# A change to a kernel

A Trainium2 kernel in raw Bass. Each change is traced through the code before it is run; then its result is given, and at the end why.

## The inputs

From the reference program:

~~~python
kernel_name = 'mk_adaln_d1_jaxref_r8_8dd2cb'
~~~

The reference program's inputs, by name, type and shape:

~~~text
L0_attn_feature: float32 [32, 256, 128]
L0_attn_wq_w: float32 [128, 128]
L0_attn_wq_b: float32 [128]
L0_attn_w2_w: float32 [128]
L0_attn_w2_b: float32 [1]
L0_attn_ln_g: float32 [128]
L0_attn_ln_b: float32 [128]
L0_ffn_router_w: float32 [128, 8]
L0_ffn_router_b: float32 [8]
L0_ffn_W1: float32 [8, 128, 512]
L0_ffn_b1: float32 [8, 512]
L0_ffn_W2: float32 [8, 512, 128]
L0_ffn_b2: float32 [8, 128]
L0_c: float32 [32, 128]
L0_wmod: float32 [128, 768]
~~~

## The kernel

This version passes the check below. Parts that the changes do not touch are left out, as marked.

~~~python
from contextlib import ExitStack
import concourse.bass as bass
from concourse import mybir
F32 = mybir.dt.float32
I32 = mybir.dt.int32
U32 = mybir.dt.uint32
ALU = mybir.AluOpType
ACT = mybir.ActivationFunctionType
AX = mybir.AxisListType
B, T, D = 32, 256, 128
W = 64
TB = 16
NBLK = T // TB
NSLOT = W // TB
G, GB = 4, B // 4
E, F = 8, 512
FC = F // 128
TOK = B * TB
NTOK = B * T
NROWT = NBLK * G
NSCAN = NBLK - NSLOT
LN_EPS = 1e-5
NFIRST = B // 4
MASKED = -1e37
TAKEN = -3e38
Q32 = 32
BY_QUADRANT = [g * GB + b8 for b8 in range(GB) for g in range(G)]
BY_QUADRANT_KEYS = [(g * GB + b8, k) for b8 in range(GB) for k in range(2) for g in range(G)]
CHUNKS = ((0, 6, 56), (6, 4, 42), (10, 3, 32), (13, 3, 32))
TILE0 = [sum(c[2] for c in CHUNKS[:n]) for n in range(len(CHUNKS))]
NTILES = sum(c[2] for c in CHUNKS)
MAXB = max(c[1] for c in CHUNKS)
MAXR = G * MAXB
MAXT = max(c[2] for c in CHUNKS)
RING = 8
LEAD = 5
for _blk0, _nb, _nt in CHUNKS:
    assert _nt >= 2 * G * _nb + E - 1
SEGMENTS = ((0, 3, None, 0, None), (3, 7, 0, 14, None), (7, 10, 1, 14, 0), (10, 12, 2, 16, 1))
TAIL = ((3, 32, (10, 11, 12)),)
TICKS = 21
STEP0 = 2
NEXT_Q = STEP0 + 8
STREAMS = {}
# ... lines 45 to 61 left out
def ring_uses(k, q):
    return (k - q + RING - 1) // RING
OUT, HIDDEN, RELU, OUTPUT, DONE = 1, 2, 3, 4, 5
def packed(k):
    return min(k // 2, 8)
CHUNK_USES = {}
WORD0, PACK = {}, {}
NWORDS = _streams()
def adaln_block_kernel(nc, feature, wq_w, wq_b, w2_w, w2_b, ln_g, ln_b, router_w, router_b,
                       W1, b1, W2, b2, c, wmod, out):
    h2_dram = nc.dram_tensor("h2_dram", [NTOK, D], F32, kind="Internal").ap()
    y_dram = nc.dram_tensor("y_dram", [1 + 2 * NTOK + 128 * NTILES + RING, D], F32, kind="Internal").ap()
    with ExitStack() as ctx:
        def sb(name, shape, dtype=F32):
            return ctx.enter_context(nc.sbuf_tensor(name, shape, dtype))
        def sem(name):
            return ctx.enter_context(nc.semaphore(name))
        ps_h = ctx.enter_context(nc.psum_tensor("ps_h", [128, 2, 512], F32))
        ps_y = ctx.enter_context(nc.psum_tensor("ps_y", [128, 512], F32))
        ps_x = ctx.enter_context(nc.psum_tensor("ps_x", [128, 512], F32))
        ps_wide = ctx.enter_context(nc.psum_tensor("ps_wide", [128, 1024], F32))
        ps_scan = ctx.enter_context(nc.psum_tensor("ps_scan", [128, 512], F32))
        ps_epi = ctx.enter_context(nc.psum_tensor("ps_epi", [128, 512], F32))
        x_sb = sb("x_sb", [128, NBLK, G, D])
        h_T = sb("h_T", [128, NBLK, TOK])
        w1_sb = sb("w1_sb", [128, E, F + FC])
        w2_sb = sb("w2_sb", [128, E, FC, D])
        ring_rows = sb("ring_rows", [128, 2, GB, D])
        ring_T = sb("ring_T", [128, B, W])
        q_blk = sb("q_blk", [128, B, Q32])
        score = sb("score", [128, GB, W])
        prob = score
        o_rows = sb("o_rows", [128, GB, D])
        s_T = sb("s_T", [128, GB, 2, Q32])
        r_pad = sb("r_pad", [128, TB + 1, Q32])
        cross = sb("cross", [128, TB + 1, Q32])
        prod = sb("prod", [128, TB + 1, TB])
        wgt = sb("wgt", [128, TB, TB])
        coef = sb("coef", [128, Q32, Q32])
        v_rows = sb("v_rows", [128, GB, D])
        prob_T = sb("prob_T", [128, GB, 2, Q32])
        mask = sb("mask", [128, NSLOT, W])
        below = sb("below", [128, TB])
        diag = sb("diag", [128, TB])
        unit = sb("unit", [128, 2 * TB - 1])
        ident = sb("ident", [128, 128])
        small = sb("small", [128, 16 * TB])
        m_score, m_old, z_part, z_zero, m_rel = (small[:, 8 * k:8 * k + 8] for k in range(5))
        neg_max = small[:, 64:64 + TB]
        z_new, z_inv = small[:, 136:137], small[:, 144:145]
        tmp_r = sb("tmp_r", [128, TB, GB])
        tmp_d = sb("tmp_d", [128, TB, GB])
        col = sb("col", [128, TB + 1])
        gate_T = sb("gate_T", [128, 512])
# ... lines 116 to 250 left out
        s_sT = sem("s_sT")
# ... lines 252 to 257 left out
        s_o_ps = sem("s_o_ps")
        s_o = sem("s_o")
        s_r_ps = sem("s_r_ps")
        s_r = sem("s_r")
        s_cross = sem("s_cross")
        s_max = sem("s_max")
        s_e = sem("s_e")
        s_prod = sem("s_prod")
        s_sum = sem("s_sum")
        s_zsum = sem("s_zsum")
        s_zinv = sem("s_zinv")
        s_col = sem("s_col")
        s_row = sem("s_row")
        s_coef = sem("s_coef")
        s_v_ps = sem("s_v_ps")
        s_v = sem("s_v")
        s_vT_ps = sem("s_vT_ps")
        s_vT = sem("s_vT")
        s_ring = sem("s_ring")
        s_h2a = sem("s_h2a")
        s_h2r = sem("s_h2r")
        s_h2st = sem("s_h2st")
        s_h2ps = sem("s_h2ps")
        s_h2 = sem("s_h2")
        s_route = sem("s_route")
        s_pick = sem("s_pick")
        s_rank = sem("s_rank")
        s_hi = sem("s_hi")
        s_oh = sem("s_oh")
# ... lines 287 to 302 left out
        def wait_apart(eng, semaphore, value):
            value = value if isinstance(value, int) else eng.snap(value)
            eng.wait_ge(s_const, 1)
            eng.wait_ge(semaphore, value)
        def load_rows(eng, n):
            eng.dma_start(rows_in[n % 4], feature[4 * n:4 * (n + 1)].rearrange("b (h p) d -> p (b h) d", p=128)
                          ).then_inc(s_x2[n % 4], 16)
        def norm_banks(n):
            return (ps_x, ps_y) if n % 2 == 0 else (ps_scan, ps_epi)
        @block.sync
        def _(sp):
# ... lines 314 to 321 left out
            sp.dma_start(w2b_col[:, :], w2_b.rearrange("(d a) -> d a", a=1).to_broadcast([128, 1])
                         ).then_inc(s_attn_w, 16)
            sp.dma_start(lng_bc, ln_g.rearrange("(a d) -> a d", a=1).to_broadcast([128, D])).then_inc(s_attn_w, 16)
            sp.dma_start(lnb_bc, ln_b.rearrange("(a d) -> a d", a=1).to_broadcast([128, D])).then_inc(s_attn_w, 16)
            sp.dma_start(rw_sb[:, :], router_w).then_inc(s_router, 16)
            sp.dma_start(rb_sb[:, :], router_b.rearrange("(a e) -> a e", a=1).to_broadcast([128, E])
# ... lines 328 to 339 left out
            def store_values(s):
                slot = s % NSLOT
                sp.wait_ge(s_v, 2 * s + 2)
                for g in range(G):
                    row = Q32 * g + TB * (slot % 2)
                    sp.dma_start(ring_rows[row:row + TB, slot // 2, :, :],
                                 v_rows[Q32 * g:Q32 * g + TB, :, :]).then_inc(s_ring, 16)
            def store_h2(blk):
                sp.wait_ge(s_h2r, blk + 1)
                sp.dma_start(h2_dram[TOK * blk:TOK * (blk + 1), :].rearrange("(g p) d -> p g d", p=128),
                             h2_row[:, :, :]).then_inc(s_h2st, 16)
            def load_results(blk):
# ... lines 352 to 360 left out
                for k in range(2):
                    rows = 1 + k * NTOK + TOK * blk
                    sp.dma_start(yc[:, b, k, :, :],
                                 y_dram[rows:rows + TOK, :].rearrange("(g p) d -> p g d", p=128)
                                 ).then_inc(s_yc[b], 16)
            def store_result(blk):
                sp.wait_ge(s_res, blk + 1)
                for g in range(G):
                    sp.dma_start(out[GB * g:GB * (g + 1), TB * blk:TB * (blk + 1), :],
                                 yc[:, blk % 2, 0, g, :]).then_inc(s_out[blk % 2], 16)
            for blk in range(NSLOT - 1):
                store_h2(blk)
            for s0, s1, _, _, comb in SEGMENTS:
                for s in range(s0, s1):
                    first = None if comb is None else CHUNKS[comb][0] + 2 * (s - s0)
                    if first is not None:
                        load_results(first)
                        load_results(first + 1)
                        store_result(first)
                    store_h2(s + NSLOT - 1)
                    if first is not None:
                        store_result(first + 1)
                    store_values(s)
            store_h2(NBLK - 1)
            rest = range(TAIL[0][2][0], NBLK)
            for blk in rest[:2]:
                load_results(blk)
            for blk in rest:
                store_result(blk)
                if blk + 2 in rest:
                    load_results(blk + 2)
            sp.wait_ge(s_ring, 16 * G * NSCAN + ROWS0)
            sp.wait_ge(s_h2st, 16 * NBLK + SEED)
            for b in range(2):
# ... lines 395 to 398 left out
        def _(pool):
            n = [0]
            def order(ins):
                ins.then_inc(s_pool, 1)
                n[0] += 1
                pool.wait_ge(s_pool, n[0])
            order(pool.memset(ident[:, :], 0.0))
            order(pool.affine_select(out=ident[:, :], in_=ident[:, :], compare_op=ALU.not_equal, fill=1.0,
                                     base=0, pattern=[[-1, 128]], channel_multiplier=1))
            pool.sem_inc(s_ident, 1)
            order(pool.memset(mask[:, :, :], 0.0))
            order(pool.memset(below[:, :], 1.0))
            order(pool.memset(diag[:, :], 0.0))
            order(pool.memset(unit[:, :], 0.0))
            order(pool.memset(q_blk[:, :, :], 0.0))
            order(pool.memset(r_pad[:, 0:TB, :], 0.0))
            order(pool.memset(r_pad[:, TB, :], 1.0))
            order(pool.memset(coef[:, :, :], 0.0))
            order(pool.memset(eps_t[:, :], LN_EPS))
            order(pool.memset(mhalf[:, :], -0.5))
            order(pool.memset(minus1[:, :], -1.0))
            for e in range(E):
                order(pool.memset(rank_w[:, e:e + 1], float(E - e)))
            for i in range(8):
                order(pool.memset(pow8[:, i:i + 1], float(8 ** i)))
            pool.wait_ge(s_pool, n[0])
            order(pool.memset(unit[:, TB - 1:TB], 1.0))
            for g in range(G):
                rows = slice(Q32 * g, Q32 * (g + 1))
                order(pool.affine_select(out=below[rows, :], in_=below[rows, :], compare_op=ALU.is_gt, fill=0.0,
                                         base=0, pattern=[[-1, TB]], channel_multiplier=1))
                order(pool.affine_select(out=diag[rows, :], in_=diag[rows, :], compare_op=ALU.not_equal, fill=1.0,
                                         base=0, pattern=[[-1, TB]], channel_multiplier=1))
                for q in range(NSLOT):
                    m = mask[rows, q, TB * q:TB * (q + 1)]
                    order(pool.affine_select(out=m, in_=m, compare_op=ALU.is_ge, fill=MASKED,
                                             base=0, pattern=[[1, TB]], channel_multiplier=-1))
# ... lines 436 to 486 left out
            def scatter(key, n):
                _, k, _, tile0, _ = STREAMS[key]
                q = n % k % RING
                pool.wait_ge(s_yo, tile0 + n + 1 + SEED2)
                pool.indirect_dma_start(y_dram, bass.IndirectOffsetOnAxis(give_row[:, tile0 + n:tile0 + n + 1], 0),
                                        y_out[:, q, :], None).then_inc(s_give[q], 16)
            def begin(key):
                pool.wait_ge(s_tabs, STREAMS[key][0] + 1)
                blk0, nb, _ = CHUNKS[STREAMS[key][0]]
                pool.wait_ge(s_h2st, 16 * (blk0 + nb) + SEED)
                for n in range(LEAD):
                    gather(key, n)
            def body(blk, key, it):
                k, times = STREAMS[key][1:3] if key else (0, 0)
                for t in range(TICKS if blk is not None else k + DONE + 1):
                    if blk is not None and t == 1:
                        rstd_of(2 * blk + 1)
                    if blk is not None and t == EPI_NORM - 1:
                        rstd_of(2 * blk + 2)
                    if t < k and it * k + t + LEAD < k * times:
                        gather(key, it * k + t + LEAD)
                    if 0 <= t - DONE < k:
                        scatter(key, it * k + t - DONE)
# ... lines 510 to 522 left out
        def _(act):
# ... lines 524 to 541 left out
            def tanh_values(blk, slot, done):
                wait_apart(act, s_yT, blk + SEED)
                wait_apart(act, s_vT, done)
                act.activation(gate_T[:, :].rearrange("p (b t) -> p b t", t=TB),
                               ring_T[:, :, bass.ds(slot * TB, TB)], ACT.Tanh).then_inc(s_tanh, 1)
            def scale_attn(blk):
                act.wait_ge(s_rs, 2 * blk + 1)
                for g in range(G):
                    m = act.activation(z_sb[:, g, :], ps_epi[:, D * g:D * (g + 1)], ACT.Identity,
                                       scale=rstd[:, g:g + 1], bias=nmr[:, g:g + 1])
                m.then_inc(s_z, 1)
            def normalise(blk, g):
                if g == 0:
                    wait_apart(act, s_rs, 2 * blk + 2)
                act.activation(z_sb[:, g, :], x_sb[:, blk, g, :], ACT.Identity,
                               scale=rstd[:, g:g + 1], bias=nmr[:, g:g + 1]).then_inc(s_xn, 1)
            def h2_cols(blk):
                act.wait_ge(s_h2ps, blk + 1)
                act.activation(h2_T[:, :], ps_epi[:, :], ACT.Copy).then_inc(s_h2, 1)
            def top_exp(blk):
                act.wait_ge(s_rt, blk * N_RT + RT_DTOP)
                act.activation(etop, dtop, ACT.Exp).then_inc(s_etop, 1)
            def queries_out(s):
                act.wait_ge(s_q_ps, s + 1)
                act.activation(q_blk[:, :, 0:TB], ps_scan[:, :].rearrange("p (b t) -> p b t", t=TB), ACT.Identity,
                               scale=w2_col[:, 0:1], bias=wqb_w2[:, 0:1]).then_inc(s_q, 1)
            def window_exp(s):
                act.wait_ge(s_cen, s + 1)
                act.activation(prob[:, :, :], score[:, :, :], ACT.Exp).then_inc(s_p, 1)
            def zero_exp(s):
                act.activation(z_zero, m_old, ACT.Exp, scale=-1.0, bias=w2b_col[:, 0:1]).then_inc(s_ez, 1)
            def old_rows(s):
                act.wait_ge(s_o_ps, s + 1 + SEED)
                act.activation(o_rows[:, :, :], ps_wide[:, :].rearrange("p (b d) -> p b d", d=D),
                               ACT.Copy).then_inc(s_o, 1)
            def values_out(s, half):
                act.wait_ge(s_v_ps, 2 * s + 1 + half)
                if half == 0:
                    act.wait_ge(s_ring, 16 * G * s + ROWS0)
                act.activation(v_rows[:, 4 * half:4 * half + 4, :],
                               ps_wide[:, 512 * half:512 * (half + 1)].rearrange("p (b d) -> p b d", d=D),
                               ACT.Copy).then_inc(s_v, 1)
            def step_exp(s, j):
                act.wait_ge(s_max, s * TB + j + 1)
                act.activation(wgt[:, j, 0:j + 1], cross[:, 0:j + 1, j], ACT.Exp,
                               bias=neg_max[:, j:j + 1]).then_inc(s_e, 1)
            def tile_cols(n, i):
                act.wait_ge(s_xTp, n + i + 1)
                act.wait_ge(s_h1, n + i + 1)
                act.activation(x_T[:, i % 2, :], ps_x[:, 0:128], ACT.Copy).then_inc(s_xT, 1)
            def relu(n, i, f):
                if f == 0:
                    act.wait_ge(s_h1, n + i + 1 + SEED2)
                    act.wait_ge(s_y, n + i + 1)
                m = act.activation(hid[:, i % 2, f, :], ps_h[:, i % 2, 128 * f:128 * (f + 1)], ACT.Relu,
                                   bias=w1_cur[:, i % 3, F + f:F + f + 1])
                if f == FC - 1:
                    m.then_inc(s_hid, 1)
            def tile_out(n, i, used):
                act.wait_ge(s_y, n + i + 1 + SEED2)
                act.wait_ge(s_give[i % RING], 16 * used + 16)
                act.activation(y_out[:, i % RING, :], ps_y[:, 0:128], ACT.Copy).then_inc(s_yo, 1)
            def body(s, blk, done, scan, key, it, n):
                k = STREAMS[key][1] if key else 0
                for t in range(TICKS if blk is not None else k + DONE + 1):
                    if blk is not None and t == 0:
                        tanh_values(blk, blk % NSLOT, done)
                    if scan:
                        if t == 0:
                            window_exp(s)
                            zero_exp(s)
                        if STEP0 <= t < STEP0 + TB:
                            step_exp(s, t - STEP0)
                    i = t - DONE
                    if 0 <= i < k:
                        tile_out(n, i, STREAMS[key][4][i % RING] + it * ring_uses(k, i % RING) + i // RING)
                    if scan:
                        if t == STEP0 + 2:
                            old_rows(s)
                        if t == NEXT_Q:
                            queries_out(s + 1)
                        if t == STEP0 + TB:
                            values_out(s, 0)
                            values_out(s, 1)
                    if blk is not None:
                        if t == 1:
                            scale_attn(blk)
                        if EPI_NORM <= t < EPI_NORM + G:
                            normalise(blk, t - EPI_NORM)
                        if t == EPI_LOGITS:
                            h2_cols(blk)
                        if t == STEP0 + TB:
                            top_exp(blk)
                    if 0 <= t - OUT < k:
                        tile_cols(n, t - OUT)
                    if 0 <= t - RELU < k:
                        for f in range(FC):
                            relu(n, t - RELU, f)
# ... lines 640 to 652 left out
        def _(pe):
# ... lines 654 to 656 left out
            pe.transpose(ps_epi[:, B:B + E * FC], b1_rows, ident[0:E * FC, 0:E * FC])
            pe.transpose(ps_epi[:, 0:B], c_silu, ident[0:B, 0:B]).then_inc(s_ct, 1)
            pe.wait_ge(s_pro, PRO_CT)
            for n, k in enumerate((0, 1)):
# ... lines 661 to 669 left out
            def transpose_groups(dst, src, sem_done):
                for g in range(G):
                    m = pe.transpose(dst[:, 128 * g:128 * (g + 1)], src[:, 128 * g:128 * (g + 1)], ident[:, :])
                m.then_inc(sem_done, 1)
# ... lines 674 to 683 left out
            for half in range(2):
                if half:
                    pe.wait_ge(s_ring, 1)
                else:
                    pe.wait_ge(s_vT, SEED2)
                    pe.wait_ge(s_pro, PRO_GATES)
                for b in range(B):
# ... lines 691 to 694 left out
            def y_to_rows(blk):
                pe.wait_ge(s_yT, blk + 1 + SEED)
                transpose_groups(ps_epi, y_T, s_ytok)
            def h2_to_cols(blk):
                pe.wait_ge(s_h2r, blk + 1)
                for g in range(G):
                    m = pe.transpose(ps_epi[:, 128 * g:128 * (g + 1)], h2_row[:, g, :], ident[:, :])
                m.then_inc(s_h2ps, 1)
            def logits(blk):
                pe.wait_ge(s_h2, blk + 1)
                for g in range(G):
                    m = pe.matmul(ps_epi[:, E * g:E * (g + 1)], h2_T[:, 128 * g:128 * (g + 1)], rw_sb[:, :],
                                  start=True, stop=True)
                m.then_inc(s_lg, 1)
            def queries(s):
                pe.wait_ge(s_r, s * N_R + SEED)
                pe.matmul(ps_scan[:, :], wq_sb[:, :], h_T[:, (s + NSLOT) % NBLK, :], start=True,
                          stop=True).then_inc(s_q_ps, 1)
            def scores(s):
                pe.wait_ge(s_q, s + 1)
                wait_apart(pe, s_vT, 2 * s + SEED2)
                for b in BY_QUADRANT:
                    g, b8 = b // GB, b % GB
                    m = pe.matmul(ps_wide[Q32 * g:Q32 * (g + 1), W * b8:W * (b8 + 1)], q_blk[:, b, :],
                                  ring_T[:, b, :], start=True, stop=True)
                m.then_inc(s_s_ps, 1)
            def cross_scores(s):
                wait_apart(pe, s_sT, s + 1)
                wait_apart(pe, s_pT, s + 1)
                for b, k in BY_QUADRANT_KEYS:
                        g, b8 = b // GB, b % GB
                        quad = slice(Q32 * g, Q32 * (g + 1))
                        m = pe.matmul(ps_scan[quad, TB * b8:TB * (b8 + 1)], s_T[quad, b8, k, :],
                                      prob_T[quad, b8, k, 0:TB], start=(k == 0), stop=(k == 1))
                m.then_inc(s_r_ps, 1)
            def weigh_old(s):
                for b, k in BY_QUADRANT_KEYS:
                        g, b8 = b // GB, b % GB
                        quad = slice(Q32 * g, Q32 * (g + 1))
                        m = pe.matmul(ps_wide[quad, D * b8:D * (b8 + 1)], prob_T[quad, b8, k, :],
                                      ring_rows[quad, k, b8, :], start=(k == 0), stop=(k == 1))
                m.then_inc(s_o_ps, 1)
            def values(s, half):
                wait_apart(pe, s_coef, s + 1)
                pe.wait_ge(s_o, s + 1)
                for b8 in range(4 * half, 4 * half + 4):
                    for g in range(G):
                        rows = slice(Q32 * g, Q32 * g + TB)
                        m = pe.matmul(ps_wide[Q32 * g:Q32 * (g + 1), D * b8:D * (b8 + 1)], coef[rows, :, b8],
                                      o_rows[rows, b8, :], start=True, stop=True)
                m.then_inc(s_v_ps, 1)
            def values_to_cols(s, half):
                pe.wait_ge(s_v, 2 * s + 1 + half)
                for b8 in range(4 * half, 4 * half + 4):
                    m = pe.transpose(ps_wide[:, 128 * b8:128 * (b8 + 1)], v_rows[:, b8, :], ident[:, :])
                m.then_inc(s_vT_ps, 1)
            def route(n):
                blk0, nb, nt = CHUNKS[n]
                t0, nr = G * blk0, G * nb
                pe.wait_ge(s_pick, n + 1)
                pe.matmul(ps_epi[:, 0:E * nr], lower[:, :], pick[:, 0:nr, :], start=True, stop=True)
                pe.matmul(ps_epi[:, 256:256 + E * nr], ones[:, :], pick[:, 0:nr, :], start=True,
                          stop=True).then_inc(s_rank, 1)
                for m in range(2 * t0, 2 * (t0 + nr)):
                    q, c, r = m // 4, m // 2 % 2, m % 2
                    pe.wait_ge(s_oh, q + 1)
                    pe.matmul(ps_epi[:, 0:nt], oh_lo[q % 2][:, c, r, :], oh_hi[q % 2][:, c, r, 0:nt],
                              start=(m == 2 * t0), stop=(m == 2 * (t0 + nr) - 1)).then_inc(s_tab, 1)
                pe.wait_ge(s_tabs, n + 1)
            def tile_transpose(n, i, used):
                pe.wait_ge(s_xg[i % RING], 16 * used + 16)
                pe.wait_ge(s_xT, n + i + 1)
                pe.transpose(ps_x[:, 0:128], xg[:, i % RING, :], ident[:, :]).then_inc(s_xTp, 1)
            def tile_hidden(n, i):
                pe.wait_ge(s_xT, n + i + 1 + SEED)
# ... lines 770 to 775 left out
            def tile_output(n, i, e):
                pe.wait_ge(s_hid, n + i + 1 + SEED2)
                pe.wait_ge(s_yo, n + i + SEED2)
                for f in range(FC):
                    pe.matmul(ps_y[:, 0:128], hid[:, i % 2, f, :], w2_sb[:, e, f, :], start=(f == 0), stop=False)
                pe.matmul(ps_y[:, 0:128], ones[0:1, :], b2_sb[0:1, e, :], start=False, stop=True).then_inc(s_y, 1)
            pe.wait_ge(s_attn_w, 16 * 6)
            pe.wait_ge(s_router, 16 * 3)
            pe.wait_ge(s_w1, 16)
            pe.wait_ge(s_w2, 16 * E)
            def body(s, blk, scan, key, it, n):
                k = STREAMS[key][1] if key else 0
                m = packed(k)
                words = [pe.value_load(experts[0:1, bass.ds(it * (k // m) + WORD0[key] + w, 1)], min_val=0,
                                       max_val=8 ** m - 1) for w in range(k // m)] if k else []
                for t in range(TICKS if blk is not None else k + DONE + 1):
                    if scan:
                        if t == 0:
                            scores(s)
                            pe.wait_ge(s_ring, 16 * G * s + ROWS0)
                        if t == 1:
                            cross_scores(s)
                            weigh_old(s)
                        if t == NEXT_Q:
                            queries(s + 1)
                        if t == STEP0 + TB:
                            for half in range(2):
                                values(s, half)
                            for half in range(2):
                                values_to_cols(s, half)
                    if blk is not None:
                        if t == 0:
                            y_to_rows(blk)
                        if t == EPI_COLS:
                            h2_to_cols(blk)
                        if t == EPI_LOGITS:
                            logits(blk)
                    i = t - HIDDEN
                    if 0 <= i < k:
                        tile_hidden(n, i)
                    i = t - OUTPUT
                    if 0 <= i < k:
                        tile_output(n, i, words[i // m] // 8 ** (i % m) % 8)
                    if t < k:
                        tile_transpose(n, t, STREAMS[key][4][t % RING] + it * ring_uses(k, t % RING) + t // RING)
            queries(0)
            with pe.Fori(0, NSLOT - 1) as blk:
                body(None, blk, False, None, 0, 0)
            for n, (s0, s1, chunk, k, _) in enumerate(SEGMENTS):
                key = ("seg", n) if chunk is not None else None
                with pe.Fori(s0, s1) as s:
                    tile = s * k + (STREAMS[key][3] - s0 * k) if key else 0
                    body(s, s + NSLOT - 1, True, key, s - s0, tile)
                if n < len(CHUNKS) - 1:
                    route(n)
            body(None, NBLK - 1, False, None, 0, 0)
# ... lines 832 to 836 left out
        def _(dve):
            n = [0]
            def order(ins):
                ins.then_inc(s_pro, 1)
                n[0] += 1
                dve.wait_ge(s_pro, n[0])
# ... lines 843 to 877 left out
            def first_scale(k):
                dve.wait_ge(s_rstd1, 2 * k + 2)
                for i in range(8):
                    n_th = 8 * k + i
                    m = dve.tensor_scalar(rows_in[k % 4][:, i, :], rows_in[k % 4][:, i, :], mv_all[:, n_th, 0:1],
                                          rstd_all[:, n_th:n_th + 1], ALU.subtract, ALU.mult)
                m.then_inc(s_xn1, 1)
            first_stats(0)
            first_stats(1)
            def clip(dst, src):
                order(dve.tensor_copy(ga_sb, src))
                order(dve.scalar_tensor_tensor(ga_abs, ga_sb, -1.0, ga_sb, ALU.mult, ALU.max))
                order(dve.tensor_scalar(ga_abs, ga_abs, 0.25, None, ALU.max))
                order(dve.tensor_scalar(ga_sgn, ga_sb, 0.0, 2.0, ALU.is_ge, ALU.mult))
                order(dve.scalar_tensor_tensor(dst, ga_sgn, -1.0, ga_abs, ALU.add, ALU.mult))
# ... lines 893 to 910 left out
            for q in range(NSLOT):
                m = dve.tensor_copy(ring_T[:, :, TB * q:TB * (q + 1)],
                                    h_T[:, q, :].rearrange("p (b t) -> p b t", t=TB))
            m.then_inc(s_vT, 1)
            dve.sem_inc(s_vT, 1)
            for half in range(2):
                dve.wait_ge(s_rows_ps, half + 1)
                dve.tensor_copy(ring_rows[:, half, :, :], ps_wide[:, :].rearrange("p (b d) -> p b d", d=D)
                                ).then_inc(s_ring, 1)
            by_batch = "p (b t) -> p b t"
            def gate_h(blk):
                dve.wait_ge(s_tanh, blk + 1)
                dve.scalar_tensor_tensor(y_T[:, :], gate_T[:, :], 1.0, h_T[:, blk, :], ALU.add,
                                         ALU.mult).then_inc(s_yT, 1)
# ... lines 925 to 932 left out
            def stats_attn(blk):
                dve.wait_ge(s_ytok, blk + 1)
                norm_stats(lambda g: ps_epi[:, D * g:D * (g + 1)], blk + 1)
# ... lines 936 to 965 left out
            def over_e(v):
                return v.unsqueeze(2).to_broadcast([128, G, E])
            def over_g(v):
                return v.unsqueeze(1).to_broadcast([128, G, E])
            def route_a(blk):
                k = [0]
                def step(ins):
                    ins.then_inc(s_rt, 1)
                    k[0] += 1
                    dve.wait_ge(s_rt, blk * N_RT + k[0])
                dve.wait_ge(s_lg, blk + 1)
                step(dve.tensor_tensor(logit, ps_epi[:, 0:G * E].rearrange("p (g e) -> p g e", e=E),
                                       over_g(rb_sb[:, :]), ALU.add))
                hots = [hot[:, bass.ds(blk * G, G), :] for hot in (hot1, hot2)]
                for lg, eq, key, hot, top, arg in ((logit, eq1, key1, hots[0], top1, arg1),
                                                   (logit2, eq2, key2, hots[1], top2, arg2)):
                    if lg is logit2:
                        step(dve.scalar_tensor_tensor(logit2, hots[0], TAKEN, logit, ALU.mult, ALU.add))
                    step(dve.tensor_reduce(top, lg, AX.X, ALU.max))
                    step(dve.tensor_tensor(eq, lg, over_e(top), ALU.is_equal))
                    step(dve.tensor_tensor(key, eq, over_g(rank_w[:, :]), ALU.mult))
                    step(dve.tensor_reduce(arg, key, AX.X, ALU.max))
                    step(dve.tensor_tensor(hot, over_g(rank_w[:, :]), over_e(arg), ALU.is_equal))
                ins = dve.tensor_tensor(dtop, top2, top1, ALU.subtract)
                ins.then_inc(s_rt, 1)
                assert k[0] + 1 == RT_DTOP
            def route_b(blk):
                k = [RT_DTOP]
                def step(ins, last=False):
                    ins.then_inc(s_rt, 1)
                    k[0] += 1
                    if not last:
                        dve.wait_ge(s_rt, blk * N_RT + k[0])
                dve.wait_ge(s_etop, blk + 1)
                step(dve.tensor_scalar(dsum[:, :], etop, 1.0, None, ALU.add))
                step(dve.reciprocal(g1_all[:, bass.ds(blk * G, G)], dsum[:, :]))
                step(dve.tensor_tensor(g2_all[:, bass.ds(blk * G, G)], etop, g1_all[:, bass.ds(blk * G, G)],
                                       ALU.mult), last=True)
                assert k[0] == N_RT
            n_route = [0]
            def route(n):
# ... lines 1007 to 1011 left out
                def step(ins):
                    ins.then_inc(s_route, 1)
                    n_route[0] += 1
                    dve.wait_ge(s_route, n_route[0])
                dve.wait_ge(s_rt, N_RT * (blk0 + nb))
                dve.tensor_tensor(pick[:, 0:nr, :], hot1[:, rows, :], hot2[:, rows, :], ALU.add).then_inc(s_pick, 1)
                dve.wait_ge(s_rank, n + 1)
                rank = ps_epi[:, 0:E * nr].rearrange("p (r e) -> p r e", e=E)
# ... lines 1020 to 1041 left out
                step(dve.tensor_copy(hi_f[:, :, rows], part_i[:, 1, :, 0:nr]))
                dve.wait_ge(s_ring, 16 * G * SEGMENTS[n][1] + ROWS0)
                for q in range(t0 // 2, (t0 + nr) // 2):
                    two, h = slice(2 * q, 2 * q + 2), q % 2
# ... lines 1046 to 1079 left out
            def tile_weights(n, i, e):
                wait_apart(dve, s_hid, n + (i if i >= 3 else SEED2))
                dve.tensor_copy(w1_cur[:, i % 3, :], w1_sb[:, e, :]).then_inc(s_w1c, 1)
            def combine(i, blk, b, half):
                g = i % G
                y1, y2 = yc[:, b, 0, g, :], yc[:, b, 1, g, :]
                if i == 0:
                    dve.wait_ge(s_yc[b], 32 * half + 32)
                if i >= G:
                    dve.wait_ge(s_cmb, 15 * blk + i - G + 1)
# ... lines 1090 to 1092 left out
                    dve.scalar_tensor_tensor(y1, y2, g2_all[:, bass.ds(blk * G + g, 1)], y1, ALU.mult,
                                             ALU.add).then_inc(s_cmb, 1)
                elif i < 3 * G:
                    dve.tensor_tensor(y1, y1, g_ffn[:, g, :], ALU.mult).then_inc(s_cmb, 1)
                else:
                    m = dve.tensor_tensor(y1, y1, x_sb[:, blk, g, :], ALU.add)
                    m.then_inc(s_cmb if i < 4 * G - 1 else s_res, 1)
            def window_max(s):
                dve.wait_ge(s_s_ps, s + 1)
                dve.scalar_tensor_tensor(score[:, :, :], ps_wide[:, 0:512].rearrange("p (b k) -> p b k", k=W),
                                         w2b_col[:, 0:1],
                                         mask[:, s % NSLOT, :].unsqueeze(1).to_broadcast([128, GB, W]),
                                         ALU.add, ALU.add).then_inc(s_sm, 1)
                dve.wait_ge(s_sm, s * N_SM + 1)
                dve.tensor_reduce(m_score, score[:, :, :], AX.X, ALU.max).then_inc(s_sm, 1)
                dve.wait_ge(s_sm, s * N_SM + 2)
                dve.tensor_scalar(m_old, m_score, w2b_col[:, 0:1], None, ALU.max).then_inc(s_sm, 1)
                dve.wait_ge(s_sm, s * N_SM + 3)
                dve.tensor_tensor(score[:, :, :], score[:, :, :], m_old.unsqueeze(2).to_broadcast([128, GB, W]),
                                  ALU.subtract).then_inc(s_cen, 1)
                dve.transpose(s_T[:, :, :, :].rearrange("p b k i -> p (b k) i"),
                              ps_wide[:, 0:512].rearrange("p (n c) -> p n c", c=Q32)).then_inc(s_sT, 1)
            def window_sum(s):
                dve.wait_ge(s_p, s + SEED + 1)
                dve.wait_ge(s_o_ps, s + SEED)
                dve.transpose(prob_T[:, :, :, :].rearrange("p b k i -> p (b k) i"),
                              prob[:, :, :].rearrange("p b (k c) -> p (b k) c", c=Q32)).then_inc(s_pT, 1)
                dve.tensor_scalar(m_rel, m_old, w2b_col[:, 0:1], None, ALU.subtract).then_inc(s_sm, 1)
                dve.wait_ge(s_sm, s * N_SM + 4)
                dve.tensor_tensor(tmp_d[:, :, :], diag[:, :].unsqueeze(2).to_broadcast([128, TB, GB]),
                                  m_rel.unsqueeze(1).to_broadcast([128, TB, GB]), ALU.mult).then_inc(s_sm, 1)
                dve.tensor_reduce(z_part, prob[:, :, :], AX.X, ALU.add).then_inc(s_sm, 1)
                dve.wait_ge(s_sm, s * N_SM + 6)
                dve.wait_ge(s_ez, s + 1)
                dve.tensor_tensor(r_pad[:, TB, 0:GB], z_part, z_zero, ALU.add).then_inc(s_sm, 1)
            def build_system(s):
                dve.wait_ge(s_r_ps, s + 1)
                r_v = ps_scan[:, 0:GB * TB].rearrange("p (b j) -> p j b", j=TB)
                dve.tensor_tensor(tmp_r[:, :, :], r_v, below[:, :].unsqueeze(2).to_broadcast([128, TB, GB]),
                                  ALU.mult).then_inc(s_r, 1)
                dve.wait_ge(s_r, s * N_R + SEED + 1)
                dve.wait_ge(s_sm, (s + 1) * N_SM)
                dve.tensor_tensor(r_pad[:, 0:TB, 0:GB], tmp_r[:, :, :], tmp_d[:, :, :], ALU.add).then_inc(s_r, 1)
                dve.wait_ge(s_r, s * N_R + SEED + 2)
                dve.transpose(cross[:, :, :], r_pad[:, :, :]).then_inc(s_r, 1)
                dve.wait_ge(s_r, s * N_R + SEED + 3)
                dve.tensor_copy(cross[:, 0:TB, TB], cross[:, TB, 0:TB]).then_inc(s_cross, 1)
            def step_max(s, j):
                if j == 0:
                    dve.wait_ge(s_cross, s + 1)
                else:
                    dve.wait_ge(s_col, s * TB + j)
                dve.tensor_reduce(neg_max[:, j:j + 1], cross[:, 0:j + 1, j], AX.X, ALU.max,
                                  negate=True).then_inc(s_max, 1)
            def step_mix(s, j, place):
                dve.wait_ge(s_e, s * TB + j + 1)
                if j:
                    dve.wait_ge(s_row, s * TB + j)
                dve.tensor_tensor(prod[:, :, 0:j + 1], cross[:, 0:j + 1, 0:TB + 1].rearrange("p l i -> p i l"),
                                  wgt[:, j, 0:j + 1].unsqueeze(1).to_broadcast([128, TB + 1, j + 1]),
                                  ALU.mult).then_inc(s_prod, 1)
                place(4 * j + 1)
# ... lines 1155 to 1159 left out
                place(4 * j + 2)
                dve.wait_ge(s_zinv, s * TB + j + 1)
                dve.tensor_scalar(cross[:, j, 0:TB + 1], col[:, :], z_inv, None, ALU.mult).then_inc(s_col, 1)
                place(4 * j + 3)
            def step_row(s, j):
                dve.scalar_tensor_tensor(cross[:, 0:j + 1, j], wgt[:, j, 0:j + 1], z_inv,
                                         unit[:, TB - 1 - j:TB], ALU.mult, ALU.mult).then_inc(s_row, 1)
            def coefficients(s):
                dve.wait_ge(s_row, s * TB + TB)
                dve.transpose(coef[:, 0:TB, :], cross[:, 0:TB, :]).then_inc(s_coef, 1)
            def values_cols(s, half):
                wait_apart(dve, s_vT_ps, 2 * s + 1 + half)
                dve.tensor_copy(ring_T[:, :, bass.ds((s % NSLOT) * TB, TB)].rearrange(
                                    "p (g b) t -> p g b t", g=G)[:, :, 4 * half:4 * half + 4, :],
                                ps_wide[:, 512 * half:512 * (half + 1)].rearrange(
                                    "p (b g t) -> p g b t", g=G, t=Q32)[:, :, :, 0:TB]).then_inc(s_vT, 1)
            dve.wait_ge(s_router, 16 * 3)
            dve.wait_ge(s_w1, 16)
            dve.wait_ge(s_const, 1)
            dve.wait_ge(s_shift, 1)
            def body(s, blk, scan, key, it, n, comb):
                k = STREAMS[key][1] if key else 0
                m = packed(k)
                words = [dve.value_load(experts[0:1, bass.ds(it * (k // m) + WORD0[key] + w, 1)], min_val=0,
                                        max_val=8 ** m - 1) for w in range(k // m)] if k else []
                def place(p):
                    if blk is not None and p < 4 * TB:
                        epilogue(p, blk)
                    if p % 2 and p // 32 < len(comb):
                        combine(p % 32 // 2, *comb[p // 32])
                for t in range(TICKS if blk is not None else k + DONE):
                    j = t - STEP0
                    if blk is not None and t == 0:
                        gate_h(blk)
                    if scan and t == 0:
                        window_max(s)
                    if scan and t == 1:
                        window_sum(s)
                    if blk is not None and t == 1:
                        stats_attn(blk)
                    if scan and t == 1:
                        build_system(s)
                    if scan and 0 <= j < TB:
                        step_max(s, j)
                        if j:
                            step_row(s, j - 1)
                        if 0 <= t - OUT < k:
                            i = t - OUT
                            tile_weights(n, i, words[i // m] // 8 ** (i % m) % 8)
                        place(4 * j)
                        step_mix(s, j, place)
                    elif j >= 0 and not scan:
                        for p in range(4):
                            place(4 * j + p)
                    if scan and j == TB:
                        dve.wait_ge(s_col, s * TB + TB)
                        step_row(s, TB - 1)
                        coefficients(s)
                    if blk is not None and j == TB:
                        route_a(blk)
                    if scan and j == TB:
                        values_cols(s, 0)
                        values_cols(s, 1)
                    if blk is not None and j == TB:
                        route_b(blk)
                    i = t - OUT
                    if 0 <= i < k and not (scan and 0 <= j < TB):
                        tile_weights(n, i, words[i // m] // 8 ** (i % m) % 8)
            with dve.Fori(0, NSLOT - 1) as blk:
                body(None, blk, False, None, 0, 0, ())
            for n, (s0, s1, chunk, k, comb) in enumerate(SEGMENTS):
                key = ("seg", n) if chunk is not None else None
                with dve.Fori(s0, s1) as s:
                    tile = s * k + (STREAMS[key][3] - s0 * k) if key else 0
                    pair = ()
                    if comb is not None:
                        first = CHUNKS[comb][0]
                        assert first % 2 == 0
                        pair = [(s * 2 + (first - 2 * s0 + b), b, s + (first // 2 - s0)) for b in range(2)]
                    body(s, s + NSLOT - 1, True, key, s - s0, tile, pair)
                if n < len(CHUNKS) - 1:
                    route(n)
# ... lines 1242 to 1249 left out
SEED = 1
SEED2 = 2
ROWS0 = 2
PRO_SILU, PRO_CT, PRO_GATES = 3, 4, 19
RT_DTOP, N_RT = 13, 16
N_SM, N_R = 7, 3
EPI_NORM = STEP0 + 8
EPI_COLS = STEP0 + 14
EPI_LOGITS = STEP0 + 15
P_SCALE, P_RES, P_STATS, P_AGGR, P_MOD, P_SHIFT = 0, 8, 16, 24, 40, 48
_INS = ['L0_attn_feature', 'L0_attn_wq_w', 'L0_attn_wq_b', 'L0_attn_w2_w', 'L0_attn_w2_b', 'L0_attn_ln_g',
        'L0_attn_ln_b', 'L0_ffn_router_w', 'L0_ffn_router_b', 'L0_ffn_W1', 'L0_ffn_b1', 'L0_ffn_W2',
        'L0_ffn_b2', 'L0_c', 'L0_wmod']
_OUTS = [((32, 256, 128), 'float32')]
def kernel(**inputs):
# ... lines 1265 to 1270 left out
    for name in _INS:
        a = _np.ascontiguousarray(inputs[name])
        arrays[f"in_{name}_dram"] = a
        args.append(nc.dram_tensor(f"in_{name}_dram", a.shape, _mybir.dt.from_np(a.dtype), kind="ExternalInput").ap())
    for i, (shape, dtype) in enumerate(_OUTS):
        dt = _mybir.dt.from_np(_np.dtype(dtype))
        args.append(nc.dram_tensor(f"out_{i}_dram", shape, dt, kind="ExternalOutput").ap())
# ... lines 1278 to 1282 left out
~~~

## The check

Each version is built for the chip and then run in the instruction-level simulator with its race detector on. The run must end, and the outputs must be finite and agree with the reference within bounds. A version can fail by a data race, a semaphore race, a deadlock, NaN or inf, wrong values, a read of memory that it has not written, or a refusal by the build. The simulator fills memory that was never written with NaN and refuses most reads of bytes that still belong to an earlier tile.

## Change 1, to the kernel above

~~~diff
--- before.py
+++ after.py
@@ -90,6 +90,7 @@
         ring_T = sb("ring_T", [128, B, W])
         q_blk = sb("q_blk", [128, B, Q32])
         score = sb("score", [128, GB, W])
+        coef = score[:, :, :].rearrange("p b k -> p (b k)").rearrange("p (l c) -> p l c", c=Q32)
         prob = score
         o_rows = sb("o_rows", [128, GB, D])
         s_T = sb("s_T", [128, GB, 2, Q32])
@@ -97,7 +98,8 @@
         cross = sb("cross", [128, TB + 1, Q32])
         prod = sb("prod", [128, TB + 1, TB])
         wgt = sb("wgt", [128, TB, TB])
-        coef = sb("coef", [128, Q32, Q32])
+        coef_bd = sb("coef_bd", [128, GB, G, Q32])
+        own_g = sb("own_g", [128, G])
         v_rows = sb("v_rows", [128, GB, D])
         prob_T = sb("prob_T", [128, GB, 2, Q32])
         mask = sb("mask", [128, NSLOT, W])
@@ -268,12 +270,14 @@
         s_zinv = sem("s_zinv")
         s_col = sem("s_col")
         s_row = sem("s_row")
+        s_coef_T = sem("s_coef_T")
         s_coef = sem("s_coef")
         s_v_ps = sem("s_v_ps")
         s_v = sem("s_v")
         s_vT_ps = sem("s_vT_ps")
         s_vT = sem("s_vT")
         s_ring = sem("s_ring")
+        s_rows = sem("s_rows")
         s_h2a = sem("s_h2a")
         s_h2r = sem("s_h2r")
         s_h2st = sem("s_h2st")
@@ -368,6 +372,10 @@
                 for g in range(G):
                     sp.dma_start(out[GB * g:GB * (g + 1), TB * blk:TB * (blk + 1), :],
                                  yc[:, blk % 2, 0, g, :]).then_inc(s_out[blk % 2], 16)
+            def rows_stored(blocks):
+                sp.wait_ge(s_ring, 16 * G * blocks + ROWS0)
+                sp.sem_inc(s_rows, 1)
+            rows_stored(0)
             for blk in range(NSLOT - 1):
                 store_h2(blk)
             for s0, s1, _, _, comb in SEGMENTS:
@@ -381,6 +389,7 @@
                     if first is not None:
                         store_result(first + 1)
                     store_values(s)
+                    rows_stored(s + 1)
             store_h2(NBLK - 1)
             rest = range(TAIL[0][2][0], NBLK)
             for blk in rest[:2]:
@@ -413,7 +422,10 @@
             order(pool.memset(q_blk[:, :, :], 0.0))
             order(pool.memset(r_pad[:, 0:TB, :], 0.0))
             order(pool.memset(r_pad[:, TB, :], 1.0))
-            order(pool.memset(coef[:, :, :], 0.0))
+            order(pool.memset(coef_bd[:, :, :, :], 0.0))
+            order(pool.memset(own_g[:, :], 0.0))
+            for g in range(G):
+                order(pool.memset(own_g[Q32 * g:Q32 * g + TB, g:g + 1], 1.0))
             order(pool.memset(eps_t[:, :], LN_EPS))
             order(pool.memset(mhalf[:, :], -0.5))
             order(pool.memset(minus1[:, :], -1.0))
@@ -715,7 +727,7 @@
                 wait_apart(pe, s_vT, 2 * s + SEED2)
                 for b in BY_QUADRANT:
                     g, b8 = b // GB, b % GB
-                    m = pe.matmul(ps_wide[Q32 * g:Q32 * (g + 1), W * b8:W * (b8 + 1)], q_blk[:, b, :],
+                    m = pe.matmul(ps_scan[Q32 * g:Q32 * (g + 1), W * b8:W * (b8 + 1)], q_blk[:, b, :],
                                   ring_T[:, b, :], start=True, stop=True)
                 m.then_inc(s_s_ps, 1)
             def cross_scores(s):
@@ -728,26 +740,29 @@
                                       prob_T[quad, b8, k, 0:TB], start=(k == 0), stop=(k == 1))
                 m.then_inc(s_r_ps, 1)
             def weigh_old(s):
+                wait_apart(pe, s_rows, s + 1)
                 for b, k in BY_QUADRANT_KEYS:
                         g, b8 = b // GB, b % GB
                         quad = slice(Q32 * g, Q32 * (g + 1))
                         m = pe.matmul(ps_wide[quad, D * b8:D * (b8 + 1)], prob_T[quad, b8, k, :],
                                       ring_rows[quad, k, b8, :], start=(k == 0), stop=(k == 1))
                 m.then_inc(s_o_ps, 1)
-            def values(s, half):
-                wait_apart(pe, s_coef, s + 1)
-                pe.wait_ge(s_o, s + 1)
+            def values_cols(s):
+                for half in range(2):
+                    wait_apart(pe, s_coef, 2 * s + 1 + half)
+                    if half == 0:
+                        pe.wait_ge(s_o, s + 1)
+                    for b8 in range(4 * half, 4 * half + 4):
+                        at = 512 * half + G * TB * (b8 % 4)
+                        m = pe.matmul(ps_wide[:, at:at + G * TB], o_rows[:, b8, :],
+                                      coef_bd[:, b8, :, 0:TB], start=True, stop=True)
+                    m.then_inc(s_vT_ps, 1)
+            def values_rows(s, half):
+                wait_apart(pe, s_vT, 2 * s + 1 + half + SEED2)
                 for b8 in range(4 * half, 4 * half + 4):
-                    for g in range(G):
-                        rows = slice(Q32 * g, Q32 * g + TB)
-                        m = pe.matmul(ps_wide[Q32 * g:Q32 * (g + 1), D * b8:D * (b8 + 1)], coef[rows, :, b8],
-                                      o_rows[rows, b8, :], start=True, stop=True)
+                    m = pe.matmul(ps_wide[:, D * b8:D * (b8 + 1)], coef_bd[:, b8, :, :], o_rows[:, b8, :],
+                                  start=True, stop=True)
                 m.then_inc(s_v_ps, 1)
-            def values_to_cols(s, half):
-                pe.wait_ge(s_v, 2 * s + 1 + half)
-                for b8 in range(4 * half, 4 * half + 4):
-                    m = pe.transpose(ps_wide[:, 128 * b8:128 * (b8 + 1)], v_rows[:, b8, :], ident[:, :])
-                m.then_inc(s_vT_ps, 1)
             def route(n):
                 blk0, nb, nt = CHUNKS[n]
                 t0, nr = G * blk0, G * nb
@@ -790,19 +805,16 @@
                                        max_val=8 ** m - 1) for w in range(k // m)] if k else []
                 for t in range(TICKS if blk is not None else k + DONE + 1):
                     if scan:
-                        if t == 0:
-                            scores(s)
-                            pe.wait_ge(s_ring, 16 * G * s + ROWS0)
                         if t == 1:
                             cross_scores(s)
                             weigh_old(s)
                         if t == NEXT_Q:
                             queries(s + 1)
                         if t == STEP0 + TB:
-                            for half in range(2):
-                                values(s, half)
-                            for half in range(2):
-                                values_to_cols(s, half)
+                            values_cols(s)
+                            values_rows(s, 0)
+                            scores(s + 1)
+                            values_rows(s, 1)
                     if blk is not None:
                         if t == 0:
                             y_to_rows(blk)
@@ -819,6 +831,7 @@
                     if t < k:
                         tile_transpose(n, t, STREAMS[key][4][t % RING] + it * ring_uses(k, t % RING) + t // RING)
             queries(0)
+            scores(0)
             with pe.Fori(0, NSLOT - 1) as blk:
                 body(None, blk, False, None, 0, 0)
             for n, (s0, s1, chunk, k, _) in enumerate(SEGMENTS):
@@ -1099,7 +1112,7 @@
                     m.then_inc(s_cmb if i < 4 * G - 1 else s_res, 1)
             def window_max(s):
                 dve.wait_ge(s_s_ps, s + 1)
-                dve.scalar_tensor_tensor(score[:, :, :], ps_wide[:, 0:512].rearrange("p (b k) -> p b k", k=W),
+                dve.scalar_tensor_tensor(score[:, :, :], ps_scan[:, :].rearrange("p (b k) -> p b k", k=W),
                                          w2b_col[:, 0:1],
                                          mask[:, s % NSLOT, :].unsqueeze(1).to_broadcast([128, GB, W]),
                                          ALU.add, ALU.add).then_inc(s_sm, 1)
@@ -1111,7 +1124,7 @@
                 dve.tensor_tensor(score[:, :, :], score[:, :, :], m_old.unsqueeze(2).to_broadcast([128, GB, W]),
                                   ALU.subtract).then_inc(s_cen, 1)
                 dve.transpose(s_T[:, :, :, :].rearrange("p b k i -> p (b k) i"),
-                              ps_wide[:, 0:512].rearrange("p (n c) -> p n c", c=Q32)).then_inc(s_sT, 1)
+                              ps_scan[:, :].rearrange("p (n c) -> p n c", c=Q32)).then_inc(s_sT, 1)
             def window_sum(s):
                 dve.wait_ge(s_p, s + SEED + 1)
                 dve.wait_ge(s_o_ps, s + SEED)
@@ -1166,13 +1179,23 @@
                                          unit[:, TB - 1 - j:TB], ALU.mult, ALU.mult).then_inc(s_row, 1)
             def coefficients(s):
                 dve.wait_ge(s_row, s * TB + TB)
-                dve.transpose(coef[:, 0:TB, :], cross[:, 0:TB, :]).then_inc(s_coef, 1)
+                dve.transpose(coef[:, :, :], cross[:, 0:TB, :]).then_inc(s_coef_T, 1)
+                dve.wait_ge(s_coef_T, s + 1)
+                for half in range(2):
+                    some = slice(4 * half, 4 * half + 4)
+                    dve.tensor_tensor(coef_bd[:, some, :, 0:TB].rearrange("p b g l -> p g b l"),
+                                      coef[:, :, some].rearrange("p l b -> p b l").unsqueeze(1).to_broadcast(
+                                          [128, G, 4, TB]),
+                                      own_g[:, :].unsqueeze(2).unsqueeze(3).to_broadcast([128, G, 4, TB]),
+                                      ALU.mult).then_inc(s_coef, 1)
             def values_cols(s, half):
                 wait_apart(dve, s_vT_ps, 2 * s + 1 + half)
+                some = slice(4 * half, 4 * half + 4)
                 dve.tensor_copy(ring_T[:, :, bass.ds((s % NSLOT) * TB, TB)].rearrange(
-                                    "p (g b) t -> p g b t", g=G)[:, :, 4 * half:4 * half + 4, :],
-                                ps_wide[:, 512 * half:512 * (half + 1)].rearrange(
-                                    "p (b g t) -> p g b t", g=G, t=Q32)[:, :, :, 0:TB]).then_inc(s_vT, 1)
+                                    "p (g b) t -> p g b t", g=G)[:, :, some, :],
+                                ps_wide[:, 512 * half:512 * half + 4 * G * TB].rearrange(
+                                    "p (b g t) -> p g b t", g=G, t=TB)
+                                ).then_inc(s_vT, 1)
             dve.wait_ge(s_router, 16 * 3)
             dve.wait_ge(s_w1, 16)
             dve.wait_ge(s_const, 1)
@@ -1215,11 +1238,11 @@
                         dve.wait_ge(s_col, s * TB + TB)
                         step_row(s, TB - 1)
                         coefficients(s)
-                    if blk is not None and j == TB:
-                        route_a(blk)
                     if scan and j == TB:
                         values_cols(s, 0)
                         values_cols(s, 1)
+                    if blk is not None and j == TB:
+                        route_a(blk)
                     if blk is not None and j == TB:
                         route_b(blk)
                     i = t - OUT
~~~

### Trace

1. Hunks in order.
- `coef` becomes a `[128,16,32]` view of `score`. The old 4096-byte `coef` goes; `coef_bd [128,8,4,32]` and `own_g [128,4]` arrive.
- New semaphores are `s_coef_T` and `s_rows`.
- SP gains `rows_stored`, once before the stores and once per step.
- Pool clears `coef_bd` and builds `own_g`.
- PE `scores` targets `ps_scan`. `weigh_old` waits on `s_rows`. `values`/`values_to_cols` become `values_cols`/`values_rows`.
- PE `body` moves `scores(s + 1)` to t = 18, drops the `s_ring` wait, and runs `scores(0)` before the loop.
- DVE `window_max` reads `ps_scan`. `coefficients` builds `coef_bd` with two `s_coef` increments. `values_cols` reads 256 columns per bank. `route_a` follows `values_cols`.

2. Space and shapes. `score` is 8·64 = 512 floats and `coef` is 16·32 = 512, so the view is exact. `coef_bd` is 8·4·32·4 = 4096 bytes, equal to what left; `own_g` adds 16 bytes. The `ins` of the new `tensor_tensor` are `[128,4,4,16]` with free steps (0,1,32) and (1,0,0); the output is (32,128,1). Each has three free dims, which fits the three 3-D patterns that the Trainium skill's page on DVE scalar operands and state gives for this layout. All start at partition 0, so no quadrant mismatch arises.

3. Does the sharing of `score` and `coef` lose live data? In step s the last readers of `prob` are the `prob_T` transpose and the `z_part` reduce. The first is counted by `s_pT`, which `cross_scores` waits for before `s_r_ps`; the second is closed by `dve.wait_ge(s_sm, s * N_SM + 6)`. Both precede `coefficients(s)`. The transpose is followed by `dve.wait_ge(s_coef_T, s + 1)`, so the two products read finished values. Inside a segment the next write of these bytes is `window_max(s+1)`, which needs `s_s_ps` at s+2. That comes from `scores(s + 1)`, behind PE's wait for `s_coef` at 2s+2. The order holds both ways.

4. Is the block matrix right? `coef[32g+i, l, b8]` times `own_g[p, g']` is nonzero only for g' = g and i < 16. With `o_rows` as moving operand, output partition 32g+l sums over the right 16 rows; columns l = 16..31 stay at Pool's zero. In `values_cols`, out[d, 16g+l] of block b8 sits at 512·half + 64·(b8 % 4). DVE reads `"p (b g t) -> p g b t"` with t = TB: b stride 64, g stride 16. These match.

5. Contraction now spans rows 16..31 of every quadrant; could 0·NaN appear? `weigh_old` writes all 32 rows because its stationary operand has 32 columns. `prob` there is an exp of a value at most 0, since `q_blk` rows past TB are zero. `coef` rows 17..31 come from `r_pad` rows built as 0·1 + 0·m_rel, and row 16 holds the copied, normalised column. All finite, so the products are zeros.

6. Who writes the constants before first read? Pool's `order` waits after each memset, so the ones in `own_g` follow its zeros. DVE has `dve.wait_ge(s_const, 1)`, and PE's `wait_apart` also waits `s_const`. The `s_const` increment is in a left-out line; its printed use is as the gate for Pool's constants.

7. `ps_scan` now carries queries, scores, cross scores. For step 0: `queries(0)`, then ACT reads it and raises `s_q` to 1, then `scores(0)` writes after `s_q` ≥ 1. DVE reads twice, raising `s_sT` to 1; `cross_scores(0)` waits for that. `build_system` reads, and `queries(1)` waits `s_r` ≥ 4 = 3+1, after that read. `scores(1)` then waits `s_q` ≥ 2. Step 5 repeats this with `s_r` ≥ 19 and `s_q` ≥ 7. Last step s = 11: `queries(12)` and `queries_out(12)` exist already, so `s_q` = 13 is met; `s_vT` ≥ 26 = 2+24 is met. The extra scores have no reader, and no later printed line touches `ps_scan`. The place of `queries_out(0)` on ACT is left out, so that first wait rests on an unseen line.

8. `ps_wide`, two banks. `values_cols` half 0 waits `s_o` ≥ s+1, so ACT's `old_rows` has read both banks. DVE copies bank 0 after `s_vT_ps` 2s+1 while PE writes bank 1. `values_rows(s,0)` waits `s_vT` ≥ 2s+3, exactly the first copy's increment above the seed of 2; half 1 waits 2s+4. ACT then reads bank 0 while PE writes `ps_scan` and bank 1. Separate banks do not collide.

9. Does removing the `s_ring` wait expose `weigh_old(s+1)`? `rows_stored(0)` gives `s_rows` = 1 after `s_ring` ≥ 2, the two prologue copies out of `ps_wide`. `rows_stored(s+1)` waits 64(s+1)+2, then increments to s+2, which is what `weigh_old(s+1)` wants. The stored DMAs started after `s_v` ≥ 2s+2, so ACT's reads of both banks are complete too. SP alone increments `s_rows`, in order.

10. Reuse of `coef_bd` and `o_rows`. `coefficients(s+1)` follows DVE's wait for `s_r_ps`, raised by a PE matmul issued after `values_rows(s,1)`. The Trainium skill's TensorE page has matmuls start and complete in program order, so those reads are over. `old_rows(s+1)` likewise follows `s_o_ps` from a later matmul.

11. `ring_T` and cycles. `scores(s+1)` waits both copies of step s. `values_cols(s+1)` writes after `s_vT_ps` from later matmuls. At t = 18 the chain is DVE `coefficients`, PE `values_cols`, DVE copies, PE `values_rows` and `scores`, ACT `values_out`, `top_exp`. `top_exp` needs `route_a`, which needs `s_lg` from t = 17. `route_b` needs `top_exp`. With the copies ahead of `route_a`, no wait points back. In the old order `route_a` came first, so the move only frees PE sooner.

12. `route(n)`: parts are left out. Its printed `s_ring` wait at the segment end follows `s_v`, hence `values_rows`, so buffers shared there are free of those reads. PE's printed matmuls use `ps_epi` only, leaving the early scores in `ps_scan` intact.

13. Weighing: no printed line gives a fault. The riskiest access is `weigh_old` into `ps_wide` and from `ring_rows`, closed by `wait_apart(pe, s_rows, s + 1)` behind SP's ring wait. The remaining doubt lies in the unseen place of `queries_out(0)` and in builder limits. The forecast is a pass.

Verdict before the run: it passes the check (chance of passing: 80 in 100).

### Result

The version passed the check.

## Why change 1 passed

A near version failed with a data race:

~~~text
PsumBankConflict: PSUM bank conflict (core 0): PE WRITE(ps_wide) and the earlier PE WRITE(ps_wide) both use PSUM bank 4, partitions 0-31, and nothing orders them: the earlier instruction is PE instruction #359 and engine PE is only synchronized with PE instructions through #354. PSUM collision: two Tensor Engine matmuls from different row tiles (stationary operands at SBUF partitions 0 and 32, tiling mode 32x128) write the same PSUM bank quadrant (partitions 0-127 and 0-127) without ordering. The PE array runs different row tiles of one tiling mode concurrently; on trn2 this is NRT error 1004 (PSUM_COLLISION) at 4 or more fp32 columns per matmul and silently wrong sums at 1-2 columns.
[cut]
~~~

From that version to this one (the hunks that bear on the fault; 4 others are left out):

~~~diff
--- before.py
+++ after.py
@@ -98,5 +99,6 @@
         prod = sb("prod", [128, TB + 1, TB])
         wgt = sb("wgt", [128, TB, TB])
-        coef = sb("coef", [128, Q32, Q32])
+        coef_bd = sb("coef_bd", [128, GB, G, Q32])
+        own_g = sb("own_g", [128, G])
         v_rows = sb("v_rows", [128, GB, D])
         prob_T = sb("prob_T", [128, GB, 2, Q32])
@@ -420,5 +423,8 @@
             order(pool.memset(r_pad[:, 0:TB, :], 0.0))
             order(pool.memset(r_pad[:, TB, :], 1.0))
-            order(pool.memset(coef[:, :, :], 0.0))
+            order(pool.memset(coef_bd[:, :, :, :], 0.0))
+            order(pool.memset(own_g[:, :], 0.0))
+            for g in range(G):
+                order(pool.memset(own_g[Q32 * g:Q32 * g + TB, g:g + 1], 1.0))
             order(pool.memset(eps_t[:, :], LN_EPS))
             order(pool.memset(mhalf[:, :], -0.5))
@@ -743,21 +749,18 @@
                 m.then_inc(s_o_ps, 1)
             def values_cols(s):
-                wait_apart(pe, s_coef, s + 1)
-                pe.wait_ge(s_o, s + 1)
                 for half in range(2):
+                    wait_apart(pe, s_coef, 2 * s + 1 + half)
+                    if half == 0:
+                        pe.wait_ge(s_o, s + 1)
                     for b8 in range(4 * half, 4 * half + 4):
-                        for g in range(G):
-                            rows, b = slice(Q32 * g, Q32 * g + TB), g * GB + b8
-                            m = pe.matmul(ps_wide[:, TB * b:TB * (b + 1)], o_rows[rows, b8, :],
-                                          coef[rows, 0:TB, b8], start=True, stop=True)
+                        at = 512 * half + G * TB * (b8 % 4)
+                        m = pe.matmul(ps_wide[:, at:at + G * TB], o_rows[:, b8, :],
+                                      coef_bd[:, b8, :, 0:TB], start=True, stop=True)
                     m.then_inc(s_vT_ps, 1)
             def values_rows(s, half):
-                if half:
-                    wait_apart(pe, s_vT, 2 * s + 2 + SEED2)
+                wait_apart(pe, s_vT, 2 * s + 1 + half + SEED2)
                 for b8 in range(4 * half, 4 * half + 4):
-                    for g in range(G):
-                        rows, at = slice(Q32 * g, Q32 * g + TB), D * ((b8 + 4) % 8)
-                        m = pe.matmul(ps_wide[Q32 * g:Q32 * (g + 1), at:at + D], coef[rows, :, b8],
-                                      o_rows[rows, b8, :], start=True, stop=True)
+                    m = pe.matmul(ps_wide[:, D * b8:D * (b8 + 1)], coef_bd[:, b8, :, :], o_rows[:, b8, :],
+                                  start=True, stop=True)
                 m.then_inc(s_v_ps, 1)
             def route(n):
@@ -1177,5 +1180,13 @@
             def coefficients(s):
                 dve.wait_ge(s_row, s * TB + TB)
-                dve.transpose(coef[:, 0:TB, :], cross[:, 0:TB, :]).then_inc(s_coef, 1)
+                dve.transpose(coef[:, :, :], cross[:, 0:TB, :]).then_inc(s_coef_T, 1)
+                dve.wait_ge(s_coef_T, s + 1)
+                for half in range(2):
+                    some = slice(4 * half, 4 * half + 4)
+                    dve.tensor_tensor(coef_bd[:, some, :, 0:TB].rearrange("p b g l -> p g b l"),
+                                      coef[:, :, some].rearrange("p l b -> p b l").unsqueeze(1).to_broadcast(
+                                          [128, G, 4, TB]),
+                                      own_g[:, :].unsqueeze(2).unsqueeze(3).to_broadcast([128, G, 4, TB]),
+                                      ALU.mult).then_inc(s_coef, 1)
             def values_cols(s, half):
                 wait_apart(dve, s_vT_ps, 2 * s + 1 + half)
~~~

The place most easily broken is the new direct product into columns on PE. Its result spans partitions 0-127 for every batch, so contributions from different 32-row groups land in one PSUM bank. The passing version contracts all 128 rows in one matmul: `o_rows[:, b8, :]` is stationary and `coef_bd[:, b8, :, 0:TB]` moves. The products with `own_g` zero the foreign groups, so the groups keep separate columns without separate row tiles. Each half has its own bank.

The near version looped over `g` with `o_rows[rows, b8, :]` stationary, `rows` starting at 32g, and wrote `ps_wide[:, TB * b:TB * (b + 1)]`. All 32 batches fill columns 0 to 511, one bank. The message reports that case: stationary operands at partitions 0 and 32, mode 32x128, both writing bank 4, the earlier write being PE #359 while PE is synchronised with its own instructions only through #354. The pair is likely g = 0 and g = 1 of one `b8`; the message does not print it.

The rule is in the message and in the Trainium skill's PSUM page: different row tiles may not access one bank at once and software must order them. PE queue order does not. The page measured error 1004 at 4 or more columns; these matmuls have 16. The near version's `values_rows` sent each row tile to its own quadrant. Neither version was run on a chip here.

The trace in hindsight. The forecast was right. No step decided the real risk outright: step 4 checked the block matrix in `values_rows` and the column places in `values_cols`, and step 5 noted the wider contraction, but neither said that this avoids row-tile collisions, and step 8 considered only different engines on `ps_wide`. The last step named `weigh_old` as riskiest instead.

Step 5 is false in its reason: "exp of a value at most 0, since `q_blk` rows past TB are zero". The bound comes from `window_max` subtracting `m_old`, which is at least `m_score`; the zero parts of `q_blk` are `q_blk[:, :, TB:]`, the last 16 of 32 columns.

Steps 6, 7 and 12 rested partly on left-out lines (the `s_const` increment, the first `queries_out(0)`, `route`). The pass settles in the simulator that those waits are met and that the builder accepts the operands.

To carry over. When a change lets matmuls of one tiling mode with stationary operands at different 32-row starts write the same partitions of one PSUM bank, check that something orders them or that one full-height contraction replaces them; PE queue order is not enough.
